# A change to a kernel

A Trainium2 kernel in raw Bass for eight cores. Each change is traced through the code before it is run; then its result is given, and at the end why.

## The inputs

From the reference program:

~~~python
kernel_name = 'mk_seq_postln_d1_jaxref_r8_99d7b2'
~~~

The reference program's inputs, by name, type and shape, before any split over the cores:

~~~text
L0_attn_x: float32 [32, 256, 128]
L0_attn_qkv_w: float32 [384, 128]
L0_attn_qkv_b: float32 [384]
L0_attn_proj_w: float32 [128, 128]
L0_attn_proj_b: float32 [128]
L0_ffn_ln1_w: float32 [128]
L0_ffn_c_attn_w: float32 [128, 384]
L0_ffn_c_proj_w: float32 [128, 128]
L0_ffn_ln2_w: float32 [128]
L0_ffn_router_w: float32 [128, 8]
L0_ffn_w1: float32 [128, 2048]
L0_ffn_w2: float32 [2048, 128]
~~~

## The kernel

This version passes the check below. Parts that the changes do not touch are left out, as marked.

~~~python
import numpy as np
import concourse.bass as bass
from concourse import mybir
from contextlib import ExitStack
CORES = 8
C = 128
SEQ, T = 32, 256
H, HD = 16, 8
E, F = 8, 256
P = 128
UNITS = SEQ // CORES
TILES = T // P
QUADS, J = 4, 4
PAIRS, SLOT = 2, 16
PARTS = 3
GROUP = 32
LANES = 4
DATA = GROUP - 1
CHUNKS = QUADS * 2
BANK = 512
NF = E * F // P
CONSTS = 2 + 2
HALF = H // 2
UPS = 4
MSCALE = 64.0
W2_SCALE = 64.0
MASKED = 60000.0
DIAG = 1024.0
EPS = 1e-5
SCALE = HD ** -0.5
BANKS = 8
PT_SLOTS = 6
WARM_PRODUCTS = 13
LAST_TILE = ("M", "down", UNITS - 1, TILES - 1)
LAST_ORDER = ([TILES - 1], range(TILES - 1))
ORDER = """
W split 0 | W busy 0 | A pack 0 | A in 0 | W load 0 | W busy 1 | W split 1 | A qk 0 0 | W busy 2 | A in 1 | A qk 0 1
A qk 1 0 | A qk 1 1 | W bias 0 | W split 2 | A in 2 | A v 0 | A in 3 | W load 1 | A max 0 0 | A max 0 1 | A max 0 2
A split 0 | W busy 3 | A max 0 3 | A qk 2 0 | A pack 1 | A qk 2 1 | W busy 4 | A mt 0 0 | A max 0 4 | W busy 5
A max 0 5 | W vals 0 | A v 1 | A exp 0 0 | A max 0 6 | W busy 6 | A max 0 7 | W load 2 | A v 2 | A exp 0 1
A max 1 0 | A mt 0 1 | A exp 0 2 | A max 1 1 | A qk 3 0 | A exp 0 3 | W load 3 | A max 1 2 | A qk 3 1 | A exp 0 4
A exp 0 5 | A pv 0 0 | A pack 2 | A max 1 3 | A exp 0 6 | A max 1 4 | A pv 0 1 | A max 1 5 | A exp 0 7 | A max 1 6
W vals 1 | A mt 1 0 | A pv 0 2 | A max 1 7 | A pv 0 3 | W vals 2 | A split 1 | A max 2 0 | A exp 1 0 | A exp 1 1
A mt 1 1 | A pack 3 | A ut 0 | A split 2 | A exp 1 2 | A max 2 1 | A ot 0 | A max 2 2 | W vals 3 | A xpb 0 | A xpb 1
A v 3 | A split 3 | A max 2 3 | A exp 1 3 | A proj 0 | A pv 1 0 | A exp 1 4 | A exp 1 5 | W load 4 | A max 2 4
A pv 1 1 | A mt 2 0 | A max 2 5 | A exp 1 6 | A exp 1 7 | A max 2 6 | A z 0 | A max 2 7 | A pv 1 2 | A exp 2 0
A max 3 0 | B in 0 | A pv 1 3 | A max 3 1 | A exp 2 1 | W load 5 | A mt 2 1 | A exp 2 2 | B pack 0 | A ut 1
A exp 2 3 | A max 3 2 | A max 3 3 | A ot 1 | B qk 0 | A proj 1 | A exp 2 4 | A pv 2 0 | A mt 3 0 | A exp 2 5
A max 3 4 | A exp 2 6 | W load 6 | A pv 2 1 | A max 3 5 | A max 3 6 | W load 7 | A exp 2 7 | A pv 2 2 | A max 3 7
A pv 2 3 | A exp 3 0 | A z 1 | B max 0 0 | A mt 3 1 | A exp 3 1 | A ut 2 | B max 0 1 | B in 1 | A ot 2 | A exp 3 2
B max 0 2 | B max 0 3 | B qk 1 | A exp 3 3 | A exp 3 4 | A xpb 2 | A xpb 3 | A pv 3 0 | B max 0 4 | A exp 3 5
A proj 2 | A exp 3 6 | A pv 3 1 | B max 0 5 | A exp 3 7 | B max 0 6 | B pack 1 | A pv 3 2 | A z 2 | A pv 3 3
B mt 0 0 | W load 8 | B max 0 7 | B max 1 0 | A ut 3 | W split 3 | W busy 7 | B mt 0 1 | B exp 0 0 | A ot 3 | B in 2
B v 0 | B exp 0 1 | A proj 3 | B exp 0 2 | B exp 0 3 | B max 1 1 | B qk 2 | B exp 0 4 | B pv 0 0 | B max 1 2
B exp 0 5 | B max 1 3 | B v 1 | A z 3 | B pv 0 1 | B max 1 4 | B in 3 | B exp 0 6 | B max 1 5 | B exp 0 7 | W load 9
B max 1 6 | B pack 2 | B max 1 7 | B v 2 | B qk 3 | B mt 1 0 | B max 2 0 | B max 2 1 | B pv 0 2 | W split 4
B max 2 2 | B pack 3 | B pv 0 3 | B mt 1 1 | B exp 1 0 | B max 2 3 | B ut 0 | B exp 1 1 | B v 3 | B max 2 4
B exp 1 2 | B mt 2 0 | B max 2 5 | B ot 0 | B exp 1 3 | B max 2 6 | B exp 1 4 | B max 2 7 | B exp 1 5 | B proj 0
B pv 1 0 | B exp 1 6 | B exp 1 7 | B max 3 0 | B pv 1 1 | B mt 2 1 | B exp 2 0 | B max 3 1 | B z 0 | B exp 2 1
B pv 1 2 | B max 3 2 | B exp 2 2 | B max 3 3 | B pv 1 3 | B exp 2 3 | B max 3 4 | B exp 2 4 | B max 3 5 | B ut 1
B mt 3 0 | M in 0 | B exp 2 5 | B pv 2 0 | B max 3 6 | B exp 2 6 | B exp 2 7 | B pv 2 1 | B max 3 7 | M rank 0
B exp 3 0 | M logits 0 | B exp 3 1 | B pv 2 2 | B mt 3 1 | B pv 2 3 | B ot 1 | B exp 3 2 | B exp 3 3 | B ut 2
B proj 1 | B ot 2 | M route 0 | B z 1 | B exp 3 4 | B exp 3 5 | B pv 3 0 | B exp 3 6 | B exp 3 7 | B proj 2
M up 0 0 | M in 1 | B pv 3 1 | B pv 3 2 | B z 2 | M up 0 1 | B pv 3 3 | M logits 1 | M up 0 2 | B ut 3 | M rank 1
M in 2 | M up 0 3 | B ot 3 | M up 1 0 | B proj 3 | M up 1 1 | M rank 2 | M logits 2 | B z 3 | M up 1 2 | M down 0 0
M down 0 1 | M in 3 | M up 1 3 | M up 2 0 | M rank 3 | M route 1 | M up 2 1 | M logits 3 | M up 2 2 | M down 1 0
M up 2 3 | M down 1 1 | M up 3 0 | M route 2 | M up 3 1 | M up 3 2 | M route 3 | M up 3 3 | M down 2 0 | M down 2 1
M out 0 | M out 1 | M down 3 0 | M down 3 1 | M end 0 | M out 2 | M end 1 | M rest 3 | M end 2 | M out 3 | M end 3
"""
def order_of(text):
    steps = [x.split() for x in text.replace("\n", "|").split("|") if x.strip()]
    return [tuple(int(w) if w.isdigit() else w for w in x) for x in steps]
D_STEPS = {("A", "in"), ("B", "in"), ("M", "in"), ("A", "qk"), ("B", "qk"), ("A", "max"), ("B", "max"), ("A", "ut"),
           ("B", "ut"), ("A", "proj"), ("B", "proj"), ("M", "down"), ("M", "rest"), ("W", "bias")}
A_STEPS = {(s, k) for s in "AB" for k in ("v", "mt", "exp", "pv", "ot")} | {("M", "logits"), ("M", "up")}
P_STEPS = {("W", "busy")}
BUSY_PRODUCTS = 6
def banks_of(step):
    return 2 if step[1] in ("max", "exp", "up", "down") and step != LAST_TILE else 1
def opens(step):
    return step[1] == "pv" and step[3] % 2 == 0
def places(steps):
    d_at, a_at, pt_at, last, first_bank, before = {}, {}, {}, {}, {}, {}
    user = [None] * BANKS
    used = [0] * BANKS
    open_banks = set()
    when = {x: n for n, x in enumerate(steps)}
    for x in steps:
        assert last.get(x[:2], ()) < x[2:], x
        last[x[:2]] = x[2:]
        if x[:2] in D_STEPS:
            d_at[x] = len(d_at)
        if x[:2] in A_STEPS and not opens(x):
            a_at[x] = len(a_at)
        if x[1] == "exp":
            pt_at[x] = len(pt_at)
        if x in first_bank:
            open_banks.remove(first_bank[x])
            used[first_bank[x]] = when[x] + 1
        elif x[:2] in D_STEPS | A_STEPS | P_STEPS:
            n = banks_of(x)
            b = min((b for b in range(0, BANKS, n) if not open_banks & set(range(b, b + n))), key=lambda b: max(used[b:b + n]))
            olds = {y for y in user[b:b + n] if y}
            before[x] = [max(ys, key=at.get) for at in (d_at, a_at) if (ys := [y for y in olds if y in at])]
            first_bank[x] = b
            reader = None if x[:2] in P_STEPS else x
            if opens(x):
                reader = (*x[:3], x[3] + 1)
                first_bank[reader], before[reader] = b, []
                open_banks.add(b)
            user[b:b + n], used[b:b + n] = [reader] * n, [when[x] + 1] * n
    exps = list(pt_at)
    for old, new in zip(exps, exps[PT_SLOTS:]):
        assert when[old[0], "pv", old[2], old[3] // 2] < when[new], (old, new)
    assert when["W", "split", 2] < when[exps[PT_SLOTS - 1]]
    for u in range(2, UNITS):
        assert when["M", "down", u - 2, TILES - 1] < when["M", "up", u, 0]
    return d_at, a_at, pt_at, first_bank, before
def program(nc, x, w_a, b_cols, bv_col, proj_a, pb_row, ln1, w_b, proj_b, ln2, router, w1, w2,
            rope, mask, tie, out):
    f32, f16, b16 = mybir.dt.float32, mybir.dt.float16, mybir.dt.bfloat16
    ALU, ACT, AX = mybir.AluOpType, mybir.ActivationFunctionType, mybir.AxisListType
    steps = order_of(ORDER)
    d_at, a_at, pt_at, first_bank, before = places(steps)
# ... lines 125 to 128 left out
    with ctx:
        def sb(name, shape, dt=f32):
            return ctx.enter_context(nc.sbuf_tensor(name, shape, dt))
        def each(name, shape, dt=f32, n=UNITS):
            return [sb(f"{name}{i}", shape, dt) for i in range(n)]
        def sem(name):
            return ctx.enter_context(nc.semaphore(name))
        def each_sem(name):
            return [sem(f"{name}{u}") for u in range(UNITS)]
# ... lines 138 to 142 left out
        projs = {"A": sb("proj_as", [P, C]), "B": sb("proj_bs", [P, C])}
# ... lines 144 to 147 left out
        ones = sb("ones", [1, P])
        bias = sb("bias", [P, C])
        halfc = sb("halfc", [P, 2, TILES])
        lnw = {"B": sb("ln1s", [P, 1]), "M": sb("ln2s", [P, 1])}
# ... lines 152 to 160 left out
        rot = sb("rot", [P, 2, 2, T])
        qs = each("qs", [P, 2, 2, T], f16)
        qk = each("qk", [P, QUADS, 2, T], f16)
        v = each("v", [P, TILES, H, 32])
        mx = each("mx", [P, 3, H], b16)
# ... lines 166 to 199 left out
        psum = ctx.enter_context(nc.psum_tensor("psum", [P, BANKS * BANK], f32))
# ... lines 201 to 206 left out
        split_w = sem("split_w")
        high_w = sem("high_w")
        w2_scaled, w2_high, w2_split = sem("w2_scaled"), sem("w2_high"), sem("w2_split")
        pool_low, vector_low = sem("pool_low"), sem("vector_low")
        hi_done = {s: sem(f"hi_done_{s}") for s in "ABM"}
        qk_hi = sem("qk_hi")
        parted = [sem("parted_q"), sem("parted_k")]
        scaled = each_sem("scaled")
        packed = {s: each_sem(f"packed_{s}") for s in "AB"}
        mrows = {s: [each_sem(f"mrows_{s}{h}") for h in range(2)] for s in "AB"}
        mx_joined = sem("mx_joined")
        masked = sem("masked")
        xpb_done = sem("xpb_done")
        x1_done, x12_done = sem("x1_done"), sem("x12_done")
        bv_spread = sem("bv_spread")
        stats_done = {s: sem(f"stats_done_{s}") for s in "ABM"}
        rstd_done = {s: sem(f"rstd_done_{s}") for s in "ABM"}
        z_done = {s: sem(f"z_done_{s}") for s in "AB"}
        ranked, odds_done, gate_done = sem("ranked"), sem("odds_done"), sem("gate_done")
        summed = sem("summed")
        out_done = sem("out_done")
        stats_last, rstd_last, out_last = sem("stats_last"), sem("rstd_last"), sem("out_last")
        out_stored = sem("out_stored")
        dve_link, pool_link = sem("dve_link"), sem("pool_link")
        def cut(i, n, of):
            return slice(i * n // of, (i + 1) * n // of)
        def half_of(i, n):
            return cut(i, n, 2)
        W_PIECES = 4
        ACT_LOADS = (
            ("w_q", ((wa_f[:, 0:2], w_a[:, 0:2]),)),
            ("w_kv", ((wa_f[:, 2:5], w_a[:, 2:5]),)),
        )
        SP_LOADS = (
            ("rope", ((ropes[:, :, :], rope), (bcol[:, :], b_cols))),
            ("rows", ((bv[:, :], bv_col), (pb[:, :], pb_row), (projs["A"][:, :], proj_a))),
            ("w_b", ((wb_f, w_b), (lnw["B"][:, :], ln1), (projs["B"][:, :], proj_b))),
        )
        LATE_LOADS = (
            ("mask", ((masks[:, :], mask),)),
            ("w1", ((rt_f[:, :], router), (lnw["M"][:, :], ln2), (ties[:, :, :], tie))),
            *(("w1", tuple((w1_f[i][:, cut(n, E * F // 2, W_PIECES)], w1[:, cut(W_PIECES * i + n, E * F, 2 * W_PIECES)]) for n in (k, k + 1)))
              for i in range(2) for k in (0, 2)),
            *(("w2", tuple((w2_f[i][:, cut(n, NF // 2, W_PIECES)], w2[:, cut(W_PIECES * i + n, NF, 2 * W_PIECES)]) for n in (k, k + 1)))
              for i in range(2) for k in (0, 2)),
        )
        LOADS = ACT_LOADS + SP_LOADS + LATE_LOADS
        loads_of = {k: 16 * sum(len(pairs) for name, pairs in LOADS if name == k) for k, _ in LOADS}
        def banks(step):
            return psum[:, first_bank[step] * BANK:(first_bank[step] + banks_of(step)) * BANK]
        def d_done(*step):
            return d_at[step] + 1
        def a_done(*step):
            return a_at[step] + 1
        def low_made(*step):
            mine = step in vector_lows
            ups = [x for x in steps if x[:2] == step[:2] and (x in vector_lows) == mine]
            return vector_low if mine else pool_low, ups.index(step) + 1
        def max_chunk(c):
            return c // 4 * 2 + c % 4 // 2, c % 2
        block = ctx.enter_context(nc.Block())
        @block.sync
        def _(sp):
            sp.dma_start(xin[0][:, :, :], x_v[0]).then_inc(x_loaded[0], 16)
            for k, pairs in SP_LOADS[:1]:
                for dst, src in pairs:
                    sp.dma_start(dst, src).then_inc(loaded[k], 16)
            for u in range(1, UNITS):
                sp.dma_start(xin[u][:, :, :], x_v[u]).then_inc(x_loaded[u], 16)
            for k, pairs in SP_LOADS[1:]:
                for dst, src in pairs:
                    sp.dma_start(dst, src).then_inc(loaded[k], 16)
            for s, step, *args in steps:
                u = args[0]
                if step == "pack":
                    if s == "A":
                        sp.wait_ge(scaled[u], 2)
                        for w in range(2):
                            sp.wait_ge(parted[w], u + 1)
                    else:
                        sp.wait_ge(a_free, a_done("A", "exp", u, CHUNKS - 1))
                        sp.wait_ge(d_free, d_done("B", "qk", u))
                    flat = qs[u][:, :, :, :].rearrange("p w a n -> p (w a) n")
                    for part, halves in enumerate((slice(0, 4, 2), slice(1, 3), slice(0, 4, 3))):
                        sp.dma_start(qk[u][part:P:LANES, :, :, :].rearrange("p q w n -> p (q w) n"), flat[:, halves, :]).then_inc(packed[s][u], 16)
                if step == "load":
                    k, pairs = LATE_LOADS[u]
                    for dst, src in pairs:
                        sp.dma_start(dst, src).then_inc(loaded[k], 16)
                if step == "mt":
                    h = args[1]
                    sp.wait_ge(a_free, a_done(s, "mt", u, h))
                    sp.dma_start(qk[u][DATA:P:GROUP, 2 * h:2 * h + 2, 0, :], mt[u][:, h, :]).then_inc(mrows[s][h][u], 16)
                if step == "end" and u < UNITS - 1:
                    sp.wait_ge(out_done, u + 1)
                    sp.dma_start(out_v[u], z[u][:, :, :]).then_inc(out_stored, 16)
            for n, tiles in enumerate(LAST_ORDER):
                sp.wait_ge(out_last, n + 1)
                cut = slice(tiles[0], tiles[-1] + 1)
                sp.dma_start(out_v[UNITS - 1][:, cut, :], z[UNITS - 1][:, cut, :]).then_inc(out_stored, 16)
            sp.wait_ge(out_stored, 16 * (UNITS - 1 + len(LAST_ORDER)))
        @block.gpsimd
        def _(pool):
            links = [0]
            def link(instruction):
                links[0] += 1
                instruction.then_inc(pool_link, 1)
                pool.wait_ge(pool_link, links[0])
            pool.memset(ones[:, :], 1.0).then_inc(ones_set, 1)
            link(pool.memset(idf[:, :], 1.0))
            for sign in (1, -1):
                last = pool.affine_select(out=idf[:, :], in_=idf[:, :], pattern=[[sign, P]], compare_op=ALU.is_ge, fill=0.0,
                                          base=0, channel_multiplier=-sign)
                if sign == 1:
                    link(last)
            last.then_inc(ident_made, 1)
            pool.memset(halfc[:, :, :], -0.5).then_inc(consts, 1)
            pool.memset(ec[:, :, :], float(np.e)).then_inc(consts, 1)
            pool.wait_ge(ident_made, 1)
            for s, step, *args in steps:
                u = args[0]
                at = (s, step, *args)
                if step == "vals":
                    link(pool.memset(v[u][:, :, :, :], 0.0))
                    for n in range(2):
                        to = SLOT * n + HD
                        pool.memset(v[u][:, :, n::2, to:to + 1], 1.0).then_inc(v_ones, 1)
                    if u == 0:
                        pool.tensor_copy(idb[:, :], idf[:, :]).then_inc(consts, 1)
                        pool.tensor_scalar(big[:, :], idf[:, :], DIAG, 0.0, ALU.mult, ALU.add).then_inc(consts, 1)
                        pool.wait_ge(loaded["rows"], loads_of["rows"])
                        pool.tensor_copy(bv_wide[:, :], bv[:, 0:1].to_broadcast([C, P])).then_inc(bv_spread, 1)
                        pool.wait_ge(consts, CONSTS)
                if (s, step) == ("A", "split"):
                    for w in (1, 0):
                        if (u, w) == (0, 1):
                            continue
                        pool.wait_ge(d_free, d_done("A", "qk", u, w))
                        link(pool.tensor_tensor(qs[u][:, w, 0, :], rot[:, w, 0, :], rot[:, w, 1, :], ALU.add))
                        link(pool.tensor_tensor(rot[:, w, 0, :], rot[:, w, 0, :], rot[:, w, 1, :], ALU.add))
                        pool.tensor_tensor(qs[u][:, w, 1, :], rot[:, w, 0, :], qs[u][:, w, 0, :], ALU.subtract).then_inc(parted[w], 1)
                if at == ("W", "split", 4):
                    pool.wait_ge(loaded["w2"], loads_of["w2"])
                    for i in range(2):
                        pool.tensor_scalar(w2_f[i], w2_f[i], W2_SCALE, 0.0, ALU.mult, ALU.add).then_inc(w2_scaled, 1)
                    for i in range(2):
                        pool.wait_ge(w2_high, i + 1)
                        pool.tensor_tensor(w2s[:, 1, half_of(i, NF), :], w2_f[i], w2s[:, 0, half_of(i, NF), :], ALU.subtract).then_inc(w2_split, 1)
                if step == "up" and at not in vector_lows:
                    c = args[1]
                    pool.wait_ge(a_free, a_done(*at))
                    chunk = slice(UPS * c, UPS * (c + 1))
                    pool.tensor_tensor(hid[u % 2][:, 1, chunk, :], hid_f[c % 2][:, :, :], hid[u % 2][:, 0, chunk, :], ALU.subtract).then_inc(pool_low, 1)
                if (s, step) == ("A", "xpb"):
                    pool.wait_ge(d_free, max(d_done("A", "in", u), d_done("W", "bias", 0)))
                    pool.tensor_tensor(xin[u][:, :, :], xin[u][:, :, :], bias[:, :].unsqueeze(1).to_broadcast([P, TILES, C]), ALU.add).then_inc(xpb_done, 1)
                if (s, step) == ("B", "exp"):
                    c = args[1]
                    pool.wait_ge(a_free, a_done("B", "exp", u, c))
                    blocks = pt[pt_at["B", "exp", u, c] % PT_SLOTS][:, :, 0:2 * T].rearrange("p h (b n) -> p h b n", b=2)[:, :, :, 0:P]
                    pool.affine_select(out=blocks, in_=blocks, pattern=[[0, 2], [0, 2], [1, P]], compare_op=ALU.is_ge, fill=0.0,
                                       base=0, channel_multiplier=-1).then_inc(masked, 1)
                if step == "rest" or at == ("M", "out", UNITS - 1):
                    n = int(step == "out")
                    cut = slice(LAST_ORDER[n][0], LAST_ORDER[n][-1] + 1)
                    pool.wait_ge(stats_last, n + 1)
                    pool.tensor_tensor(rstd[u][:, 0, cut], ve[u][:, 0, cut], halfc[:, 0, cut], ALU.pow).then_inc(rstd_last, 1)
                if step == "proj" or (step == "out" and u < UNITS - 1):
                    pool.wait_ge(stats_done[s], u + 1)
                    n = 2 if s == "A" else 1
                    pool.tensor_tensor(rstd[u][:, 0:n, :], ve[u][:, 0:n, :], halfc[:, 0:n, :], ALU.pow).then_inc(rstd_done[s], 1)
                if (s, step) == ("A", "z"):
                    pool.wait_ge(rstd_done["A"], u + 1)
                    for i in range(TILES):
                        last = pool.tensor_scalar(x1[u][:, i, :], ya[u][:, i, :], mv[u][:, i, 0:1], rstd[u][:, 0, i:i + 1], ALU.subtract, ALU.mult)
                    last.then_inc(x1_done, 1)
                if (s, step) == ("B", "z"):
                    pool.wait_ge(x1_done, u + 1)
                    pool.tensor_tensor(x12[u][:, :, :], x2[u][:, :, :], x1[u][:, :, :], ALU.add).then_inc(x12_done, 1)
                    pool.wait_ge(x12_done, u + 1)
                if step == "rank":
                    pool.wait_ge(ranked, u + 1)
                    pool.tensor_tensor(odds[u][:, :, :], ec[:, :, :], fall[u][:, :, :], ALU.pow).then_inc(odds_done, 1)
                if step == "down" and at != LAST_TILE:
                    i = args[1]
                    n = TILES * u + i
                    pool.wait_ge(d_free, d_done("M", "down", u, i))
                    t = tmp[n % 2]
                    for half in (4, 2, 1):
                        link(pool.tensor_tensor(t[:, 0:half, :], t[:, 0:half, :], t[:, half:2 * half, :], ALU.add))
                    pool.tensor_tensor(acc[u][:, i, :], t[:, 0, :], x12[u][:, i, :], ALU.add).then_inc(summed, 1)
                    pool.wait_ge(summed, n + 1)
        @block.scalar
        def _(act):
            for k, pairs in ACT_LOADS:
                for dst, src in pairs:
                    act.dma_start(dst, src).then_inc(loaded[k], 16)
            for s, step, *args in steps:
                u = args[0]
                at = (s, step, *args)
                if at in a_at:
                    n = a_at[at]
                    ps = banks(at)
                    act.wait_ge(a_full, n + 1)
                if at in (("W", "split", 0), ("W", "split", 1)):
                    k, groups = ("w_q", slice(0, 2)) if u == 0 else ("w_kv", slice(2, 5))
                    act.wait_ge(loaded[k], loads_of[k])
                    act.activation(wa[:, 0, groups, :], wa_f[:, groups], ACT.Copy).then_inc(high_w, 1)
                if at == ("W", "split", 2):
                    act.wait_ge(loaded["w_b"], loads_of["w_b"])
                    act.activation(wb[:, 0, :, :], wb_f, ACT.Copy, scale=lnw["B"][:, 0:1]).then_inc(high_w, 1)
                if at == ("W", "split", 3):
                    act.wait_ge(loaded["w1"], loads_of["w1"])
                    act.activation(rts[:, 0, :], rt_f[:, :], ACT.Copy, scale=lnw["M"][:, 0:1])
                    for i in range(2):
                        last = act.activation(w1s[:, 0, half_of(i, E * F)], w1_f[i], ACT.Copy, scale=lnw["M"][:, 0:1])
                    last.then_inc(high_w, 1)
                if at == ("W", "split", 4):
                    act.wait_ge(w2_scaled, 2)
                    for i in range(2):
                        act.activation(w2s[:, 0, half_of(i, NF), :], w2_f[i], ACT.Copy).then_inc(w2_high, 1)
                if step == "in":
                    act.wait_ge(d_full, d_at[at] + 1)
                    act.activation(xs[u][:, 0, :], banks(at)[:, 0:T], ACT.Copy).then_inc(hi_done[s], 1)
                if (s, step) == ("B", "qk"):
                    act.wait_ge(d_full, d_at[at] + 1)
                    act.activation(qs[u][:, :, 0, :], banks(at)[:, 0:2 * T].rearrange("p (w n) -> p w n", w=2), ACT.Copy).then_inc(qk_hi, 1)
                if step == "v":
                    act.wait_ge(v_ones, 2 * (u + 1))
                    pairs = v[u][:, :, :, :].rearrange("p t (m s) r -> p (t m) (s r)", s=2)
                    for i in range(2):
                        to = i * (32 + SLOT)
                        last = act.activation(pairs[:, :, to:to + HD], ps[:, 0:T].rearrange("p (m s d) -> p m s d", s=2, d=HD)[:, :, i, :], ACT.Copy)
                    last.then_inc(a_free, 1)
                if step == "mt":
                    act.activation(mt[u][:, args[1], :], ps[0:HALF, 0:T], ACT.Copy, scale=-1.0 / MSCALE).then_inc(a_free, 1)
                if step == "exp":
                    if pt_at[at] == PT_SLOTS - 1:
                        act.wait_ge(split_w, 3)
                    n = T + (T if s == "A" else P)
                    src = ps[:, :].rearrange("p (h n) -> p h n", h=2)[:, :, 0:n]
                    act.activation(pt[pt_at[at] % PT_SLOTS][:, :, 0:n], src, ACT.Exp, scale=SCALE).then_inc(a_free, 1)
                if step == "pv" and not opens(at):
                    if u >= 1:
                        act.wait_ge(d_free, d_done(s, "ut", u - 1))
                    act.activation(ut[s][:, args[1] // 2, :], ps[:, 0:T], ACT.Copy).then_inc(a_free, 1)
                if step == "logits":
                    act.activation(lg[u][:, :, :], ps[:, 0:TILES * E].rearrange("p (t e) -> p t e", e=E), ACT.Copy).then_inc(a_free, 1)
                if step == "ot":
                    act.activation(ot[u][:, :], ps[:, 0:T], ACT.Copy).then_inc(a_free, 1)
                if step == "up":
                    c = args[1]
                    n = UPS * u + c
                    if n >= 2:
                        act.wait_ge(*low_made("M", "up", (n - 2) // UPS, (n - 2) % UPS))
                    src = ps[:, :].rearrange("p (c n) -> p c n", c=UPS)
                    act.activation(hid_f[n % 2][:, :, :], src, ACT.Gelu)
                    act.activation(hid[u % 2][:, 0, UPS * c:UPS * (c + 1), :], src, ACT.Gelu).then_inc(a_free, 1)
        @block.tensor
        def _(pe):
            def three(dst, wide, moving, start=True, stop=True):
                for n, (a, b) in enumerate(((0, 0), (1, 0), (0, 1))):
                    last = pe.matmul(dst, wide(a), moving(b), start=start and n == 0, stop=stop and n == 2)
                return last
            def turned(dst, src):
                for i in range(TILES):
                    last = pe.transpose(dst[:, i * P:(i + 1) * P], src[:, i, :], idf[:, :])
                return last
            for _ in range(WARM_PRODUCTS):
                pe.matmul(psum[:, 0:T], nc.const_aps.tensor(1.0, [P, P], b16), nc.const_aps.tensor(1.0, [P, T], b16), start=True, stop=True)
            for s, step, *args in steps:
                u = args[0]
                at = (s, step, *args)
                if at in first_bank:
                    ps, full = banks(at), d_full if at in d_at else a_full
                    for old in before[at]:
                        if old in d_at:
                            pe.wait_ge(d_free, d_done(*old))
                        else:
                            pe.wait_ge(a_free, a_done(*old))
                if step == "busy":
                    for _ in range(BUSY_PRODUCTS):
                        pe.matmul(ps[:, 0:T], nc.const_aps.tensor(1.0, [P, P], b16), nc.const_aps.tensor(1.0, [P, T], b16), start=True, stop=True)
                if step == "in":
                    if s == "A":
                        pe.wait_ge(x_loaded[u], 16)
                        if u == 0:
                            pe.wait_ge(ident_made, 1)
                    else:
                        pe.wait_ge(z_done["A" if s == "B" else "B"], u + 1)
                    turned(ps, xin[u] if s == "A" else z[u]).then_inc(full, 1)
                if step == "bias":
                    pe.wait_ge(loaded["rows"], loads_of["rows"])
                    pe.wait_ge(ones_set, 1)
                    pe.wait_ge(bv_spread, 1)
                    pe.matmul(ps[:, 0:C], bv_wide[:, :], projs["A"][:, :], start=True, stop=False)
                    pe.matmul(ps[:, 0:C], ones[0:1, :], pb[0:1, :], start=False, stop=True).then_inc(full, 1)
                if step in ("qk", "v"):
                    w, groups = (wa, 4) if s == "A" else (wb, 2)
                    if u == 0:
                        pe.wait_ge(split_w, 3 if s == "B" else 1 if at == ("A", "qk", 0, 0) else 2)
                    pe.wait_ge(d_free, d_done(s, "in", u))
                if step == "qk":
                    gs = range(2) if s == "B" or args[1] == 0 else range(2, 4)
                    for n, g in enumerate(gs):
                        last = three(ps[:, n * T:(n + 1) * T], lambda a: w[:, a, g, :], lambda b: xs[u][:, b, :])
                    last.then_inc(full, 1)
                if step == "v":
                    for i in range(TILES):
                        last = three(ps[:, i * P:(i + 1) * P], lambda a: xs[u][:, a, i * P:(i + 1) * P], lambda b: w[:, b, groups, :])
                    last.then_inc(full, 1)
                if step == "max":
                    c = args[1]
                    q, pair = max_chunk(c)
                    if c == 0:
                        pe.wait_ge(packed[s][u], 16 * PARTS)
                    if s == "B" and (u, c) == (0, 0):
                        pe.wait_ge(loaded["mask"], loads_of["mask"])
                    for qt in (1, 0):
                        for i in range(2):
                            g = GROUP * (2 * pair + i)
                            keys = T if s == "A" or qt == 1 else P
                            to = i * BANK + (0 if qt == 1 else T)
                            last = pe.matmul(ps[:, to:to + keys], qk[u][g:g + DATA, q, 0, qt * P:(qt + 1) * P], qk[u][g:g + DATA, q, 1, 0:keys],
                                             start=s == "A" or qt == 1, stop=s == "A")
                    if s == "B":
                        for i in range(2):
                            last = pe.matmul(ps[:, i * BANK + P:i * BANK + 3 * P], big[:, :], masks[:, :].unsqueeze(1).to_broadcast([P, 2, P]),
                                             start=False, stop=True)
                    last.then_inc(full, 1)
                if step == "mt":
                    h = args[1]
                    if (s, u, h) == ("A", 0, 0):
                        pe.wait_ge(consts, CONSTS)
                    if s == "A":
                        pe.wait_ge(d_free, d_done(s, "max", u, 4 * h + 3))
                    else:
                        pe.wait_ge(mx_joined, 2 * u + h + 1)
                    for qt in range(TILES):
                        last = pe.matmul(ps[0:HALF, qt * P:(qt + 1) * P], mx[u][:, 2 - qt, HALF * h:HALF * (h + 1)], idb[:, :], start=True, stop=True)
                    last.then_inc(full, 1)
                if step == "exp":
                    c = args[1]
                    q, js = c // 2, (c % 2 * 2, c % 2 * 2 + 1)
                    if c % 4 == 0:
                        pe.wait_ge(mrows[s][c // 4][u], 16)
                    for kt in range(2):
                        for i, j in enumerate(js):
                            g = GROUP * j
                            start = P if s == "B" and kt else 0
                            to = i * BANK + kt * T
                            last = pe.matmul(ps[:, to:to + T - start], qk[u][g:g + GROUP, q, 1, kt * P:(kt + 1) * P], qk[u][g:g + GROUP, q, 0, start:T],
                                             start=True, stop=True)
                    last.then_inc(full, 1)
                if step == "pv":
                    q = args[1]
                    if q == 0:
                        pe.wait_ge(a_free, a_done(s, "v", u))
                    if s == "A":
                        pe.wait_ge(a_free, a_done("A", "exp", u, 2 * q + 1))
                    else:
                        pe.wait_ge(masked, CHUNKS * u + 2 * q + 2)
                    for kt in range(2):
                        start = P if s == "B" and kt else 0
                        for j in range(J):
                            probs = pt[pt_at[s, "exp", u, 2 * q + j // 2] % PT_SLOTS][:, j % 2, kt * T:(kt + 1) * T - start]
                            last = pe.matmul(ps[32 * j:32 * j + 32, start:T], v[u][:, kt, 2 * (J * (q // 2) + j) + q % 2, :], probs,
                                             start=kt == 0 and q % 2 == 0, stop=kt == 1 and q % 2 == 1)
                    if not opens(at):
                        last.then_inc(full, 1)
                if step == "ut":
                    pe.wait_ge(a_free, a_done(s, "pv", u, QUADS - 1))
                    for i in range(TILES):
                        for g in range(PAIRS):
                            to = (PAIRS * i + g) * P
                            last = pe.transpose(ps[:, to:to + P], ut[s][:, g, i * P:(i + 1) * P], idf[:, :])
                    last.then_inc(full, 1)
                if step == "ot":
                    pe.wait_ge(d_free, d_done(s, "ut", u))
                    turned(ps, o[u]).then_inc(full, 1)
                if step == "proj":
                    pe.wait_ge(a_free, a_done(s, "ot", u))
                    if (s, u) == ("B", 0):
                        pe.wait_ge(loaded["w_b"], loads_of["w_b"])
                    for i in range(TILES):
                        last = pe.matmul(ps[:, i * P:(i + 1) * P], ot[u][:, i * P:(i + 1) * P], projs[s][:, :], start=True, stop=True)
                    last.then_inc(full, 1)
                if step == "logits":
                    pe.wait_ge(d_free, d_done("M", "in", u))
                    if u == 0:
# ... lines 597 to 610 left out
                if step in ("down", "rest"):
# ... lines 612 to 617 left out
                    experts = range(E // 2, E) if step == "rest" else range(E // 2 if at == LAST_TILE else E)
                    for n, e in enumerate(experts):
                        for k in range(2):
                            f = 2 * e + k
# ... lines 622 to 625 left out
        def _(dve):
            links = [0]
            def link(instruction):
                links[0] += 1
                instruction.then_inc(dve_link, 1)
                dve.wait_ge(dve_link, links[0])
            def stats_of(src, u, tiles=range(TILES)):
                for i in tiles:
                    last = dve.bn_stats(stats[u][:, i, :], src[u][:, i, :])
                link(last)
                for i in tiles:
                    last = dve.bn_aggr(mv[u][:, i, :], stats[u][:, i, :])
                link(last)
                cut = slice(tiles[0], tiles[-1] + 1)
                return dve.tensor_scalar(ve[u][:, 0, cut], mv[u][:, cut, 1], EPS, None, ALU.add)
            def normalised(dst, src, u, k, tiles=range(TILES)):
                for i in tiles:
                    last = dve.tensor_scalar(dst[u][:, i, :], src[u][:, i, :], mv[u][:, i, 0:1], rstd[u][:, k, i:i + 1], ALU.subtract, ALU.mult)
                return last
            def wide(ap):
                return ap.unsqueeze(2).to_broadcast([P, TILES, E])
            def gated(dst, ps, i, es, u):
                n = es.stop - es.start
                return dve.tensor_tensor(dst[:, es, :], ps[:, 0:n * C].rearrange("p (e c) -> p e c", e=n),
                                         gate[u][:, i, es].unsqueeze(2).to_broadcast([P, n, C]), ALU.mult)
            for u in range(UNITS):
                for w, value in enumerate((0.0, MSCALE)):
                    twice = float(np.full(2, value, np.float16).view(np.float32)[0])
                    dve.memset(qk[u][:, :, w, :].bitcast(f32), twice).then_inc(scaled[u], 1)
            for s, step, *args in steps:
                u = args[0]
                at = (s, step, *args)
                if at in d_at:
                    n = d_at[at]
                    ps = banks(at)
                    dve.wait_ge(d_full, n + 1)
                if step == "bias":
                    dve.tensor_copy(bias[:, :], ps[:, 0:C]).then_inc(d_free, 1)
                if at in (("W", "split", 0), ("W", "split", 1)):
                    dve.wait_ge(high_w, u + 1)
                    groups = slice(0, 2) if u == 0 else slice(2, 5)
                    dve.tensor_tensor(wa[:, 1, groups, :], wa_f[:, groups], wa[:, 0, groups, :], ALU.subtract).then_inc(split_w, 1)
                if at == ("W", "split", 2):
                    dve.wait_ge(high_w, 3)
                    dve.scalar_tensor_tensor(wb[:, 1, :, :], wb_f, lnw["B"][:, 0:1], wb[:, 0, :, :], ALU.mult, ALU.subtract).then_inc(split_w, 1)
                if at == ("W", "split", 3):
                    dve.wait_ge(high_w, 4)
                    dve.scalar_tensor_tensor(rts[:, 1, :], rt_f[:, :], lnw["M"][:, 0:1], rts[:, 0, :], ALU.mult, ALU.subtract)
# ... lines 674 to 677 left out
                if step == "in":
                    dve.wait_ge(hi_done[s], u + 1)
                    dve.tensor_tensor(xs[u][:, 1, :], ps[:, 0:T], xs[u][:, 0, :], ALU.subtract).then_inc(d_free, 1)
                if (s, step) == ("A", "qk"):
                    if u == 0:
                        dve.wait_ge(loaded["rope"], loads_of["rope"])
                    w = args[1]
                    if u >= 1:
                        dve.wait_ge(parted[w], u)
                    for k in range(2):
                        last = dve.scalar_tensor_tensor(rot[:, w, k, :], ps[:, k * T:(k + 1) * T], bcol[:, 2 * w + k:2 * w + k + 1],
                                                        ropes[:, k, :], ALU.add, ALU.mult)
                    last.then_inc(d_free, 1)
                    if (u, w) == (0, 1):
                        dve.wait_ge(d_free, d_done(*at))
                        link(dve.tensor_tensor(qs[u][:, 1, 0, :], rot[:, 1, 0, :], rot[:, 1, 1, :], ALU.add))
                        link(dve.tensor_tensor(rot[:, 1, 0, :], rot[:, 1, 0, :], rot[:, 1, 1, :], ALU.add))
                        dve.tensor_tensor(qs[u][:, 1, 1, :], rot[:, 1, 0, :], qs[u][:, 1, 0, :], ALU.subtract).then_inc(parted[1], 1)
                if (s, step) == ("B", "qk"):
                    dve.wait_ge(qk_hi, u + 1)
                    dve.tensor_tensor(qs[u][:, :, 1, :], ps[:, 0:2 * T].rearrange("p (w n) -> p w n", w=2), qs[u][:, :, 0, :], ALU.subtract).then_inc(d_free, 1)
                if step == "max":
                    c = args[1]
# ... lines 701 to 705 left out
                    else:
                        blocks = ps[:, :].rearrange("p (h n) -> p h n", h=2)[:, :, 0:3 * P].rearrange("p h (b n) -> p b h n", b=3)
                        dve.tensor_reduce(mx[u][:, :, heads], blocks, AX.X, ALU.max).then_inc(d_free, 1)
                        if c % 4 == 3:
                            half = slice(HALF * (c // 4), HALF * (c // 4 + 1))
                            dve.wait_ge(d_free, d_done("B", "max", u, c))
                            dve.tensor_tensor(mx[u][:, 1, half], mx[u][:, 1, half], mx[u][:, 0, half], ALU.max).then_inc(mx_joined, 1)
                if step == "ut":
                    heads = ps[:, :].rearrange("p (h r) -> p h r", r=SLOT)
# ... lines 715 to 780 left out
                if step == "end":
# ... lines 782 to 784 left out
                    else:
                        for n, tiles in enumerate(LAST_ORDER):
                            dve.wait_ge(rstd_last, n + 1)
                            normalised(z, acc, u, 0, tiles).then_inc(out_last, 1)
_INS = ["x", "w_a", "b_cols", "bv_col", "proj_a", "pb_row", "ln1", "w_b", "proj_b", "ln2", "router", "w1", "w2",
# ... lines 790 to 803 left out
def kernel(L0_attn_x, L0_attn_qkv_w, L0_attn_qkv_b, L0_attn_proj_w, L0_attn_proj_b, L0_ffn_ln1_w,
# ... lines 805 to 810 left out
    w = np.asarray(L0_attn_qkv_w).reshape(3, C, C)
    bias = np.asarray(L0_attn_qkv_b).reshape(3, C)
    w_b = np.asarray(L0_ffn_c_attn_w).reshape(C, 3, C)
    arrays = {
        "x": np.asarray(L0_attn_x).reshape(SEQ * T, C),
        "w_a": np.stack([w[0][columns].T, w[0][swapped].T, w[1][columns].T, w[1][swapped].T, w[2][paired].T], axis=1),
        "b_cols": np.stack([bias[0][columns], bias[0][swapped], bias[1][columns], bias[1][swapped]], axis=1),
        "bv_col": bias[2][paired].reshape(C, 1),
        "proj_a": np.asarray(L0_attn_proj_w).T[paired],
        "pb_row": np.asarray(L0_attn_proj_b).reshape(1, C),
# ... lines 821 to 833 left out
    args = [nc.dram_tensor(f"in_{k}", shapes[k], mybir.dt.from_np(arrays[k].dtype), kind="ExternalInput").ap() for k in _INS]
    out = nc.dram_tensor("out_0", (rows, C), mybir.dt.float32, kind="ExternalOutput").ap()
# ... lines 836 to 841 left out
~~~

## The check

Each version is built for the chip and then run in the instruction-level simulator with its race detector on. The run must end, and the outputs must be finite and agree with the reference within bounds. A version can fail by a data race, a semaphore race, a deadlock, NaN or inf, wrong values, a read of memory that it has not written, or a refusal by the build. The simulator fills memory that was never written with NaN and refuses most reads of bytes that still belong to an earlier tile.

## Change 1, to the kernel above

~~~diff
--- before.py
+++ after.py
@@ -34,8 +34,8 @@
 LAST_TILE = ("M", "down", UNITS - 1, TILES - 1)
 LAST_ORDER = ([TILES - 1], range(TILES - 1))
 ORDER = """
-W split 0 | W busy 0 | A pack 0 | A in 0 | W load 0 | W busy 1 | W split 1 | A qk 0 0 | W busy 2 | A in 1 | A qk 0 1
-A qk 1 0 | A qk 1 1 | W bias 0 | W split 2 | A in 2 | A v 0 | A in 3 | W load 1 | A max 0 0 | A max 0 1 | A max 0 2
+W split 0 | W busy 0 | A in 0 | W load 0 | W busy 1 | W split 1 | A qk 0 0 | W busy 2 | A in 1 | A qk 0 1 | A qk 1 0
+A qk 1 1 | W bias 0 | W split 2 | A in 2 | A v 0 | A in 3 | W load 1 | A pack 0 | A max 0 0 | A max 0 1 | A max 0 2
 A split 0 | W busy 3 | A max 0 3 | A qk 2 0 | A pack 1 | A qk 2 1 | W busy 4 | A mt 0 0 | A max 0 4 | W busy 5
 A max 0 5 | W vals 0 | A v 1 | A exp 0 0 | A max 0 6 | W busy 6 | A max 0 7 | W load 2 | A v 2 | A exp 0 1
 A max 1 0 | A mt 0 1 | A exp 0 2 | A max 1 1 | A qk 3 0 | A exp 0 3 | W load 3 | A max 1 2 | A qk 3 1 | A exp 0 4
@@ -278,7 +278,13 @@
                     sp.dma_start(dst, src).then_inc(loaded[k], 16)
             for s, step, *args in steps:
                 u = args[0]
-                if step == "pack":
+                at = (s, step, *args)
+                if at == ("A", "pack", 0):
+                    sp.wait_ge(scaled[0], 1)
+                    sp.wait_ge(parted[0], 1)
+                    for part, half in enumerate((0, 1, 0)):
+                        sp.dma_start(qk[0][part:P:LANES, :, 0, :], qs[0][:, 0, half, :]).then_inc(packed["A"][0], 16)
+                elif step == "pack":
                     if s == "A":
                         sp.wait_ge(scaled[u], 2)
                         for w in range(2):
@@ -428,6 +434,11 @@
                 if step == "in":
                     act.wait_ge(d_full, d_at[at] + 1)
                     act.activation(xs[u][:, 0, :], banks(at)[:, 0:T], ACT.Copy).then_inc(hi_done[s], 1)
+                if at == ("A", "pack", 0):
+                    act.wait_ge(scaled[0], 2)
+                    act.wait_ge(parted[1], 1)
+                    for part, half in enumerate((0, 0, 1)):
+                        act.dma_start(qk[0][part:P:LANES, :, 1, :], qs[0][:, 1, half, :]).then_inc(packed["A"][0], 16)
                 if (s, step) == ("B", "qk"):
                     act.wait_ge(d_full, d_at[at] + 1)
                     act.activation(qs[u][:, :, 0, :], banks(at)[:, 0:2 * T].rearrange("p (w n) -> p w n", w=2), ACT.Copy).then_inc(qk_hi, 1)
@@ -519,7 +530,7 @@
                     c = args[1]
                     q, pair = max_chunk(c)
                     if c == 0:
-                        pe.wait_ge(packed[s][u], 16 * PARTS)
+                        pe.wait_ge(packed[s][u], 16 * PARTS * (2 if (s, u) == ("A", 0) else 1))
                     if s == "B" and (u, c) == (0, 0):
                         pe.wait_ge(loaded["mask"], loads_of["mask"])
                     for qt in (1, 0):
~~~

### Trace

1. Hunks in order:
 - ORDER: `A pack 0` moves from third place to just before `A max 0 0`. `W load 0` and `W load 1` now precede it. Host tables in `places` are affected.
 - SP: `at` is defined. For `("A", "pack", 0)` SP waits `scaled[0]` >= 1 and `parted[0]` >= 1, then issues three DMAs into `qk[0][part:P:LANES, :, 0, :]` from `qs[0][:, 0, half, :]`. The old branch becomes `elif`.
 - ACT: for the same step it waits `scaled[0]` >= 2 and `parted[1]` >= 1, then issues three DMAs into the w=1 plane.
 - PE: the wait on `packed["A"][0]` becomes 16*3*2 = 96. Other units and stream B keep 48.

2. Same bytes as before? The old `flat` index is 2w+a. `slice(0, 4, 2)` gives (w0 a0, w1 a0), `slice(1, 3)` gives (w0 a1, w1 a0), and `slice(0, 4, 3)` gives (w0 a0, w1 a1). For q the halves over parts 0, 1, 2 are 0, 1, 0, and for k they are 0, 0, 1. The new tuples `(0, 1, 0)` on SP and `(0, 0, 1)` on ACT are these. The high×high, low×high and high×low products remain.

3. Shapes. The destination is 128/4 = 32 partitions × 4 quads × 256, which is 32768 elements. The source is 128 × 256 = 32768. In the old form, flat order sent source partition p to p' = p//4 and quad p%4, since 32×(4·2)×256 was walked against 128×2×256. The new walk (p', q, n) against (p, n) gives p = 4p'+q again. Is a 3-D destination against a 2-D source accepted? The unchanged `mt` DMA does that: `qk[u][DATA:P:GROUP, 2 * h:2 * h + 2, 0, :]` is [4, 2, 256] and `mt[u][:, h, :]` is [8, 256]. Both new operands are f16 in SBUF, so there is no cast, and ACT already issues plain DMAs in `ACT_LOADS`. Each side takes partitions from dim 0 alone, which is what the Trainium skill asks of SBUF-side DMA patterns. Runs are 512 bytes.

4. Does `scaled[0]` >= 1 cover the w=0 plane? DVE runs `for w, value in enumerate((0.0, MSCALE))`, so the first increment belongs to w=0, and both increments come from one in-order queue. In addition, `parted[0]` is raised by Pool after `pool.wait_ge(d_free, d_done("A", "qk", u, w))`, a DVE step that follows every memset. ACT waits for both increments before writing w=1. The memset-to-DMA order holds on both planes.

5. Producers of `qs[0]`. For w=0, Pool at `A split 0` writes half 0 under `link`, updates `rot` under `link`, then writes half 1 with `then_inc(parted[w], 1)`. At 1 both halves are in place, because half 0 was waited for through `pool_link`. For w=1 at u=0, Pool skips `(0, 1)`, and DVE writes both halves inside `if (u, w) == (0, 1)`, linked the same way, ending in `then_inc(parted[1], 1)`. So each issuer waits on the semaphore of exactly the plane it reads.
 Can Pool's later u=1 increment satisfy ACT's `parted[1]` >= 1 before DVE's own? DVE's `qk 1 1` waits `parted[1]` >= 1, and Pool's u=1 work waits `d_free` for `qk 1 1`. DVE's increment is therefore necessarily first.

6. Completion count. Three SP DMAs and three ACT DMAs add 16 each, reaching 96. DMAs from two queues finish in any order, and intermediate values name no particular DMA, by the Trainium skill's DMA page. The wait is for the full total, so it needs every increment. No printed line reads a partial value, and nothing else raises `packed["A"][0]`, because unit 0's old branch is excluded by the `if`. Stream B has its own semaphores, still three DMAs and 48.

7. Do SP and ACT writes collide? They are unordered with each other, but w=0 and w=1 are different 512-byte runs of each partition row, interleaved by quad. The planes share no byte.

8. Later users. PE `max` for unit 0 follows the wait for 96 in its own stream at c == 0. `exp` comes after `mrows`, whose DMA follows `mt`, which follows `max`. Those row writes go to partitions 31, 63, 95 and 127, which are lane 3; parts 0–2 never touch them. `B qk 0` overwrites `qs[0]` on ACT only after `d_full` for that PE step, behind the 96 wait in PE order, so all six reads have finished. `B pack 0` overwrites `qk[0]` after the last A `exp`.

9. ACT newly blocks at `A pack 0`: can that make a cycle? It needs DVE's `qk 0 1`, which needs PE's `qk 0 1`. That needs `xs[0]` from `hi_done` (ACT, earlier), `split_w` 2 (after ACT's `W split 0` and `1`, earlier), rope (SP, at the start), and banks freed by earlier steps. ACT's preceding `v 0` waits `v_ones` and PE's `v 0`. PE reaches that through `W bias 0`, which waits `bv_spread` from Pool's `vals 0`. Pool reaches `vals 0` after `split 0`, needing only DVE's `qk 0 0` and the rows load. DVE's `qk 1 0` waits `parted[0]` >= 1 from that same Pool step. Nothing here waits on the new ACT DMAs; PE meets them first at `max 0 0`, issued earlier in ACT's order.

10. SP waits for `parted[0]`, listed after `A pack 0` in ORDER but on Pool's own stream, with no earlier Pool step held by `max`. SP's rope, x, rows and `w_b` loads are already issued before its loop. No cycle forms through SP either.

11. Loads 0 and 1 lose the wait that stood before them. They write `masks`, `rt_f`, `lnw["M"]` and `ties`. The allocation lines for masks, router and ties are left out, so aliasing cannot be read; they are indexed as whole tensors, whereas `wb_f` and `w1_f[i]` are used as ready views. Loads 2 onward still follow both pack 0 and pack 1. SP no longer waits `parted[1]` at 1, but pack 1 waits it at 2.

12. `places`: `pack` is in none of the sets. Removing and reinserting it renumbers `when` without changing the order of bank-using steps, so the `min` over `used` picks the same banks. `A pack 0` still precedes `A pack 1`, so the monotonicity assert holds, as do the order asserts.

13. Weighing: no fault is found. The riskiest new access is ACT's three DMAs, which read `qs[0][:, 1]` and write the k plane. They are closed by `act.wait_ge(parted[1], 1)`, `act.wait_ge(scaled[0], 2)` and PE's wait for 96. What remains is the unseen aliasing of the two earlier loads and the semaphore shared by two queues. The forecast is a pass.

Verdict before the run: it passes the check (chance of passing: 88 in 100).

### Result

The version passed the check. It also gave the right result on a Trainium2 chip.

## Why change 1 passed

A near version deadlocked:

~~~text
DeadlockException: Deadlock detected!
simulate(): machine quiescent with 47 timeline(s) still parked — deadlock:
  core 0 I-182: parked on SemWait { wait: SyncWait { sync_type: semaphore, id: 101, ant_name: Some("d_free"), wait_mode: sem_ge_imm, wait_value: Some(2), wait_reg: None }, receive_overhead_ns: 35 }
  core 0 I-3013: parked on SemWait { wait: SyncWait { sync_type: semaphore, id: 127, ant_name: Some("hi_done_A"), wait_mode: sem_ge_imm, wait_value: Some(1), wait_reg: None }, receive_overhead_ns: 7 }
[cut]
~~~

From that version to this one:

~~~diff
--- before.py
+++ after.py
@@ -35,6 +35,6 @@
 LAST_ORDER = ([TILES - 1], range(TILES - 1))
 ORDER = """
-W split 0 | W busy 0 | A pack 0 | A in 0 | W load 0 | W busy 1 | W split 1 | A qk 0 0 | W busy 2 | A in 1 | A qk 0 1
-A qk 1 0 | A qk 1 1 | W bias 0 | W split 2 | A in 2 | A v 0 | A in 3 | W load 1 | A max 0 0 | A max 0 1 | A max 0 2
+W split 0 | W busy 0 | A in 0 | W load 0 | W busy 1 | W split 1 | A qk 0 0 | W busy 2 | A in 1 | A qk 0 1 | A qk 1 0
+A qk 1 1 | W bias 0 | W split 2 | A in 2 | A v 0 | A in 3 | W load 1 | A pack 0 | A max 0 0 | A max 0 1 | A max 0 2
 A split 0 | W busy 3 | A max 0 3 | A qk 2 0 | A pack 1 | A qk 2 1 | W busy 4 | A mt 0 0 | A max 0 4 | W busy 5
 A max 0 5 | W vals 0 | A v 1 | A exp 0 0 | A max 0 6 | W busy 6 | A max 0 7 | W load 2 | A v 2 | A exp 0 1
~~~

The place where it could most easily have broken is ACT's new blocking wait, `act.wait_ge(parted[1], 1)`. ACT runs its stream in order, and that count comes from DVE's `(u, w) == (0, 1)` branch. The branch follows PE's `A qk 0 1`, which needs both halves of `xs[0]`. ACT writes the first half at `A in 0`, with `then_inc(hi_done[s], 1)`. The rule, from the code, is that an in-order engine must issue everything its wait depends on before that wait.

The ORDER row `W load 1 | A pack 0 | A max 0 0` keeps this right: ACT has passed `W split 1` and `A in 0` to `A in 3`, and PE first asks for 96 just after.

In the near version `A pack 0` stood before `A in 0`. ACT would stop there, so `hi_done_A` would stay at 0. The message shows I-3013 parked on `hi_done_A` >= 1, which is DVE's wait at `A in 0`. I-182, parked on `d_free` >= 2, is likely Pool at `A split 0`: `A qk 0 0` is the second D step. ACT's own entry is in the cut part, so its place in the cycle is read from the code.

The original kernel had the early position safely, because only SP waited for `parted` there.

The trace in hindsight. Step 9 decided it: it traced `parted[1]` back through `A qk 0 1` to "`xs[0]` from `hi_done` (ACT, earlier)", the very edge that the near version reverses. Step 6 closed the other main risk: six DMAs of 16 give 96, and PE waits for the full total. Step 11 rested on left-out allocation lines for the early loads; the simulator run and the separate chip run both gave right results, with no sign of aliasing there. The doubt about one semaphore filled from two queues showed no fault in either run.

To carry over. When a DMA issue and its waits move to another engine's in-order stream, check that everything the waited count depends on from that engine is issued before the new wait.
